# Synchronisation of the FFN-input evacuation (the xf stage) between ScalarE, VectorE and GpSimd

A Trainium2 kernel in raw Bass, reviewed for correctness before it was run.

## The reference

~~~python
import numpy as np
import jax
import jax.numpy as jnp
def _softmax(x, axis=-1):
    return jax.nn.softmax(x, axis=axis)
def _gelu(x):
    return jax.nn.gelu(x, approximate=True)
def _silu(x):
    return jax.nn.silu(x)
def _sigmoid(x):
    return jax.nn.sigmoid(x)
def _layernorm(x, axis=-1, eps=1e-05):
    m = jnp.mean(x, axis=axis, keepdims=True)
    v = jnp.var(x, axis=axis, keepdims=True)
    return (x - m) / jnp.sqrt(v + eps)
def _scatter_add(tgt, idx, src, axis=0):
    return tgt.at[idx].add(src)
def _segment_sum(src, seg, n):
    return jax.ops.segment_sum(src, seg, n)
kernel_name = 'mk_cond_seq_d2_seqx_r4_4821d2'
def setup_inputs(seed: int=0):
    np.random.seed(seed)
    _w = jnp.asarray
    def _rec_inputs():
        import jax
        import jax.numpy as jnp
        _rk = jax.random.key(seed)
        x = -0.0003929 + 0.9999 * jax.random.normal(jax.random.fold_in(_rk, 1), (8, 512, 256), jnp.float32)
        _lenS = 512 - jax.random.randint(jax.random.fold_in(_rk, 7), (8,), 0, max(1, 512 // 4) + 1, jnp.int32)
        _lenS2 = 512 - jax.random.randint(jax.random.fold_in(_rk, 8), (8,), 0, max(1, 512 // 4) + 1, jnp.int32)
        cond_256 = -0.0209273 + 1.04763 * jax.random.normal(jax.random.fold_in(_rk, 11), (8, 64), jnp.float32)
        return (x, cond_256)
    x, cond_256 = _rec_inputs()
    def _L0_cond_setup():
        import jax, jax.numpy as jnp
        import numpy as np
        EPS = 1e-06
        def act_quant(x):
            scale = 127.0 / jnp.clip(jnp.max(jnp.abs(x), axis=-1, keepdims=True), 1e-05, None)
            return jnp.clip(jnp.round(x * scale), -128.0, 127.0) / scale
        def weight_quant(w):
            scale = 1.0 / jnp.clip(jnp.mean(jnp.abs(w)), 1e-05, None)
            return jnp.clip(jnp.round(w * scale), -1.0, 1.0) / scale
        key = jax.random.key(seed)
        k0, k1, k2, k3, k4 = jax.random.split(key, 5)
        B, S, D, FF, C = (4, 1024, 256, 1024, 64)
        return {'x': jax.random.normal(k0, (B, S, D), jnp.float32), 'cond': jax.random.normal(k1, (B, C), jnp.float32), 'norm_w': jax.random.normal(k2, (D, C), jnp.float32) * 0.02, 'up_w': jax.random.normal(k3, (2 * FF, D), jnp.float32) * 0.02, 'down_w': jax.random.normal(k4, (D, FF), jnp.float32) * 0.02}
    _L0_cond_all = _L0_cond_setup()
    _L0_cond_in = {k: v for k, v in _L0_cond_all.items() if k in ('norm_w', 'up_w', 'down_w')}
    del _L0_cond_all
    def _L1_cond_setup():
        import jax, jax.numpy as jnp
        import numpy as np
        from math import sqrt
        D_MODEL = 256
        N_HEADS = 16
        D_T = 64
        D_HID = 4 * D_MODEL
        EPS = 1e-06
        def _rmsnorm(x):
            return x * jax.lax.rsqrt(jnp.mean(x * x, axis=-1, keepdims=True) + EPS)
        def _ada_rmsnorm(x, t, gamma_w, beta_w):
            gamma = (t @ gamma_w.T)[:, None, :]
            beta = (t @ beta_w.T)[:, None, :]
            return gamma * _rmsnorm(x) + beta
        def _attention(x, W_q, W_k, W_v, W_o):
            b, l, dm = x.shape
            d_head = dm // N_HEADS
            scale = sqrt(N_HEADS / dm)
            def split(y):
                return y.reshape(b, l, N_HEADS, d_head).transpose(0, 2, 1, 3)
            q = split(x @ W_q.T)
            k = split(x @ W_k.T)
            v = split(x @ W_v.T)
            attn = jax.nn.softmax(scale * jnp.einsum('bnqd,bnkd->bnqk', q, k), axis=-1)
            o = jnp.einsum('bnqk,bnkd->bnqd', attn, v)
            o = o.transpose(0, 2, 1, 3).reshape(b, l, dm)
            return o @ W_o.T
        def _swiglu(x, gate_w, hidden_w, out_w, out_b):
            return jax.nn.silu(x @ gate_w.T) * (x @ hidden_w.T) @ out_w.T + out_b
        key = jax.random.key(seed)
        ks = jax.random.split(key, 16)
        s = 0.02
        inp = {'x': jax.random.normal(ks[0], (4, 512, D_MODEL), dtype=jnp.float32), 't': jax.random.normal(ks[1], (4, D_T), dtype=jnp.float32), 'attn_gamma_w': jax.random.normal(ks[2], (D_MODEL, D_T), dtype=jnp.float32) * s, 'attn_beta_w': jax.random.normal(ks[3], (D_MODEL, D_T), dtype=jnp.float32) * s, 'W_q': jax.random.normal(ks[4], (D_MODEL, D_MODEL), dtype=jnp.float32) * s, 'W_k': jax.random.normal(ks[5], (D_MODEL, D_MODEL), dtype=jnp.float32) * s, 'W_v': jax.random.normal(ks[6], (D_MODEL, D_MODEL), dtype=jnp.float32) * s, 'W_o': jax.random.normal(ks[7], (D_MODEL, D_MODEL), dtype=jnp.float32) * s, 'attn_alpha_w': jax.random.normal(ks[8], (D_MODEL, D_T), dtype=jnp.float32) * s, 'ffn_gamma_w': jax.random.normal(ks[9], (D_MODEL, D_T), dtype=jnp.float32) * s, 'ffn_beta_w': jax.random.normal(ks[10], (D_MODEL, D_T), dtype=jnp.float32) * s, 'gate_w': jax.random.normal(ks[11], (D_HID, D_MODEL), dtype=jnp.float32) * s, 'hidden_w': jax.random.normal(ks[12], (D_HID, D_MODEL), dtype=jnp.float32) * s, 'out_w': jax.random.normal(ks[13], (D_MODEL, D_HID), dtype=jnp.float32) * s, 'out_b': jnp.zeros((D_MODEL,), dtype=jnp.float32), 'ffn_alpha_w': jax.random.normal(ks[14], (D_MODEL, D_T), dtype=jnp.float32) * s}
        return inp
    _L1_cond_all = _L1_cond_setup()
    _L1_cond_in = {k: v for k, v in _L1_cond_all.items() if k in ('attn_gamma_w', 'attn_beta_w', 'W_q', 'W_k', 'W_v', 'W_o', 'attn_alpha_w', 'ffn_gamma_w', 'ffn_beta_w', 'gate_w', 'hidden_w', 'out_w', 'out_b', 'ffn_alpha_w')}
    del _L1_cond_all
    return {'x': x, 'cond_256': cond_256, 'L0_cond_norm_w': _L0_cond_in['norm_w'], 'L0_cond_up_w': _L0_cond_in['up_w'], 'L0_cond_down_w': _L0_cond_in['down_w'], 'L1_cond_attn_gamma_w': _L1_cond_in['attn_gamma_w'], 'L1_cond_attn_beta_w': _L1_cond_in['attn_beta_w'], 'L1_cond_W_q': _L1_cond_in['W_q'], 'L1_cond_W_k': _L1_cond_in['W_k'], 'L1_cond_W_v': _L1_cond_in['W_v'], 'L1_cond_W_o': _L1_cond_in['W_o'], 'L1_cond_attn_alpha_w': _L1_cond_in['attn_alpha_w'], 'L1_cond_ffn_gamma_w': _L1_cond_in['ffn_gamma_w'], 'L1_cond_ffn_beta_w': _L1_cond_in['ffn_beta_w'], 'L1_cond_gate_w': _L1_cond_in['gate_w'], 'L1_cond_hidden_w': _L1_cond_in['hidden_w'], 'L1_cond_out_w': _L1_cond_in['out_w'], 'L1_cond_out_b': _L1_cond_in['out_b'], 'L1_cond_ffn_alpha_w': _L1_cond_in['ffn_alpha_w']}
def reference(x, cond_256, L0_cond_norm_w, L0_cond_up_w, L0_cond_down_w, L1_cond_attn_gamma_w, L1_cond_attn_beta_w, L1_cond_W_q, L1_cond_W_k, L1_cond_W_v, L1_cond_W_o, L1_cond_attn_alpha_w, L1_cond_ffn_gamma_w, L1_cond_ffn_beta_w, L1_cond_gate_w, L1_cond_hidden_w, L1_cond_out_w, L1_cond_out_b, L1_cond_ffn_alpha_w):
    import jax
    import jax.numpy as jnp
    def _L0_cond_ref(x, cond, norm_w, up_w, down_w):
        import jax, jax.numpy as jnp
        import numpy as np
        EPS = 1e-06
        def act_quant(x):
            scale = 127.0 / jnp.clip(jnp.max(jnp.abs(x), axis=-1, keepdims=True), 1e-05, None)
            return jnp.clip(jnp.round(x * scale), -128.0, 127.0) / scale
        def weight_quant(w):
            scale = 1.0 / jnp.clip(jnp.mean(jnp.abs(w)), 1e-05, None)
            return jnp.clip(jnp.round(w * scale), -1.0, 1.0) / scale
        scale = cond @ norm_w.T + 1.0
        ms = jnp.mean(x * x, axis=-1, keepdims=True)
        h = x * (scale[:, None, :] * jax.lax.rsqrt(ms + EPS))
        u = h @ up_w.T
        val, gate = jnp.split(u, 2, axis=-1)
        h = val * jax.nn.gelu(gate, approximate=False)
        hq = h + jax.lax.stop_gradient(act_quant(h) - h)
        wq = down_w + jax.lax.stop_gradient(weight_quant(down_w) - down_w)
        y = hq @ wq.T
        return y + x
    def _L1_cond_ref(x, t, attn_gamma_w, attn_beta_w, W_q, W_k, W_v, W_o, attn_alpha_w, ffn_gamma_w, ffn_beta_w, gate_w, hidden_w, out_w, out_b, ffn_alpha_w):
        import jax, jax.numpy as jnp
        import numpy as np
        from math import sqrt
        D_MODEL = 256
        N_HEADS = 16
        D_T = 64
        D_HID = 4 * D_MODEL
        EPS = 1e-06
        def _rmsnorm(x):
            return x * jax.lax.rsqrt(jnp.mean(x * x, axis=-1, keepdims=True) + EPS)
        def _ada_rmsnorm(x, t, gamma_w, beta_w):
            gamma = (t @ gamma_w.T)[:, None, :]
            beta = (t @ beta_w.T)[:, None, :]
            return gamma * _rmsnorm(x) + beta
        def _attention(x, W_q, W_k, W_v, W_o):
            b, l, dm = x.shape
            d_head = dm // N_HEADS
            scale = sqrt(N_HEADS / dm)
            def split(y):
                return y.reshape(b, l, N_HEADS, d_head).transpose(0, 2, 1, 3)
            q = split(x @ W_q.T)
            k = split(x @ W_k.T)
            v = split(x @ W_v.T)
            attn = jax.nn.softmax(scale * jnp.einsum('bnqd,bnkd->bnqk', q, k), axis=-1)
            o = jnp.einsum('bnqk,bnkd->bnqd', attn, v)
            o = o.transpose(0, 2, 1, 3).reshape(b, l, dm)
            return o @ W_o.T
        def _swiglu(x, gate_w, hidden_w, out_w, out_b):
            return jax.nn.silu(x @ gate_w.T) * (x @ hidden_w.T) @ out_w.T + out_b
        a_alpha = (t @ attn_alpha_w.T)[:, None, :]
        x = x + a_alpha * _attention(_ada_rmsnorm(x, t, attn_gamma_w, attn_beta_w), W_q, W_k, W_v, W_o)
        f_alpha = (t @ ffn_alpha_w.T)[:, None, :]
        return x + f_alpha * _swiglu(_ada_rmsnorm(x, t, ffn_gamma_w, ffn_beta_w), gate_w, hidden_w, out_w, out_b)
    x = _L0_cond_ref(x, cond_256, L0_cond_norm_w, L0_cond_up_w, L0_cond_down_w)
    x = _L1_cond_ref(x, cond_256, L1_cond_attn_gamma_w, L1_cond_attn_beta_w, L1_cond_W_q, L1_cond_W_k, L1_cond_W_v, L1_cond_W_o, L1_cond_attn_alpha_w, L1_cond_ffn_gamma_w, L1_cond_ffn_beta_w, L1_cond_gate_w, L1_cond_hidden_w, L1_cond_out_w, L1_cond_out_b, L1_cond_ffn_alpha_w)
    return x
_drawn_inputs = setup_inputs
def setup_inputs(seed=0):
    import zlib
    import numpy as np
    out = dict(_drawn_inputs(seed))
    spreads = {'L1_cond_out_b': (0.0, 0.1)}
    factors = {}
    for name, (base, spread) in spreads.items():
        noise = np.random.default_rng([zlib.crc32(name.encode()), seed]).standard_normal(out[name].shape)
        drawn = base * np.exp(spread * noise) if base else spread * noise
        out[name] = jnp.asarray(drawn.astype(out[name].dtype))
    for name, factor in factors.items():
        out[name] = (out[name] * factor).astype(out[name].dtype)
    return out
~~~

## The kernel before

This version failed with a data race:

~~~text
PsumBankConflict: PSUM bank conflict (core 0): Activation READ(bank3) and the earlier DVE READ(bank3) both use PSUM bank 3, partitions 0-31, and nothing orders them: the earlier instruction is DVE instruction #565 and engine Activation is only synchronized with DVE instructions through #562. Two engines may not access one 2048-byte PSUM bank within the same 32-partition quadrant at the same time, reads included and whether or not their bytes overlap (here partitions 0-127 on DVE and 0-127 on Activation): the bank is one single-ported RAM per partition and the hardware does not arbitrate. On trn2 the NEFF runs to completion and NRT reports TRAINIUM_NC_ERROR_TYPE_PSUM_COLLISION (NRT_EXEC_COMPLETED_WITH_ERR, code 1004), a colliding read can return corrupted data and a colliding Activation or DVE write is mostly dropped; measured for every pairing of a PE write, an Activation read or write and a DVE read or write in one block, clean across quadrants and across banks. Order the two with a semaphore wait, or put them on different banks. (neuron-cc's scheduler fences such pairs, in a pass concourse does not run; Tile serializes the accesses to each PSUM bank.)
[cut]
~~~

Parts that the change does not touch are left out, as marked.

~~~python
import concourse.bass as bass
from concourse import mybir
from contextlib import ExitStack
def cond_seq_kernel(nc, x_tok, xT, condT, vec_wT, up_wT, down_wT, wqT, wkT, wvT, woT, gate_wT, hidden_wT,
                    out_wT, out_b, out):
    f32 = mybir.dt.float32
    f32r = mybir.dt.float32r
    bf16 = mybir.dt.bfloat16
    ALU = mybir.AluOpType
    ACT = mybir.ActivationFunctionType
    AX = mybir.AxisListType
    P = 128
    B = condT.shape[1]
    C = condT.shape[0]
    D = vec_wT.shape[2]
    KD = D // P
    S = xT.shape[0] * P // B
    T = S // P
    FF = down_wT.shape[0]
    KF = FF // P
    NH = gate_wT.shape[1] // P
    HD = 16
    G = 4
    J = 4
    GP = G // 2
    W = 512
    EPS = 1e-6
    ROUND = 1.5 * 2.0 ** 23
    QMAX = 127.0
    PARTS = ((0, 0), (0, 1), (1, 0))
    ROWS = 3 * HD
    SROWS = ROWS + 2
    ctx = ExitStack()
    with ctx:
        def sb(stack, name, shape, dt=f32, side="left"):
            return stack.enter_context(nc.sbuf_tensor(name, shape, dt, side=side))
        def sem(name):
            return ctx.enter_context(nc.semaphore(name))
        def dram(name, shape):
            return nc.dram_tensor(name, shape, f32, kind="Internal").ap()
# ... lines 41 to 43 left out
        single = [ctx.enter_context(nc.psum_tensor(f"bank{i}", [P, W], f32)) for i in range(6)]
        raw_pair = ctx.enter_context(nc.psum_tensor("raw_pair", [P, 2, W], f32))
# ... lines 46 to 106 left out
        WO = 3
        CHUNKS = [slice(FF, FF + W), slice(0, W), slice(FF + W, FF + 2 * W), slice(W, 2 * W)]
# ... lines 109 to 146 left out
        fbias_loaded = sem("fbias_loaded")
        pair_full = [sem("bank_a_full"), sem("bank_b_full")]
        pair_free = [sem("bank_a_free"), sem("bank_b_free")]
        q_in_high = sem("q_in_high")
        q_in_low = sem("q_in_low")
        f_in_high = sem("f_in_high")
        f_in_low = sem("f_in_low")
        qk_high = sem("qk_high")
# ... lines 155 to 219 left out
        UP, TURN, DOWN, NORM, STORE = 1, 3, 3, 4, 5
        STEPS = B * T + STORE
# ... lines 222 to 550 left out
        PIECES = [(n, part) for n in range(7) for part in range((1, 1, 1, 1, 4, 4, 4)[n])]
        def pieces_at(n):
            return [i for i in range(len(PIECES)) if n == (3 + i if i < 2 else 5 + (i - 2) // 2)]
        XA_AT, SPLIT_AT, ONES_AT, QK_AT, STACK_AT = 11, 13, (15, 16), (16, 17), 19
        RAWS_AT, XA_NEXT_AT = 23, 17
        def raws_before(n):
            return (n - RAWS_AT,) if 0 <= n - RAWS_AT < AHEAD else ()
        STACK_SP = [(0, half, r) for half in range(2) for r in range(ROWS // HD)] + [(1, half, 0) for half in range(2)]
# ... lines 559 to 666 left out
        SOFTMAX_SCALE = HD ** -0.5
        HALF = T // 2
        RAWS = 2 * T
        AHEAD = RAWS + 3
        HALVES = 2 * G * T
        SHIFTS = 8 * 16
        STACK = 12 * 16
        RESERVED = NH - 2
# ... lines 675 to 678 left out
        PROJECTION = [(a, m, k) for k in range(KD) for a, m in PARTS]
        def qk_pe(pe, c, m, w, use, bank=None):
# ... lines 681 to 684 left out
            for i, (a, wp, k) in enumerate(PROJECTION):
                last = nc.tensor.matmul(bank[:], weight[wp][:, k, m * P:(m + 1) * P], xa_part[a][:, k, :],
                                        start=(i == 0), stop=(i == 5))
            last.then_inc(pair_full[w], 1)
        def qk_act(act, m, w, use, bank=None):
            bank = ab[w] if bank is None else bank
            act.wait_ge(pair_full[w], use + 1)
            nc.scalar.activation(staging(m, w)[0], bank[:], ACT.Copy, scale=SOFTMAX_SCALE if w == 0 else 1.0) \
                .then_inc(qk_high, 1)
# ... lines 694 to 702 left out
                          .bitcast(f32), staging(m, w)[part][64 * half:64 * half + 64, :].bitcast(f32)) \
                .then_inc(stacked[m], 16)
        def stack_sp(sp, m, uses, scores=None, all_rows=False):
            for w in range(2):
                sp.wait_ge(pair_free[w], credited(pair_free[w], uses[w] + 1))
                if scores is not None:
                    sp.wait_ge(score_full, scores)
                for r in range(ROWS // HD - (2 if w == 1 and not all_rows else 0)):
                    for half in range(2):
                        stack_dma(sp, m, w, half, r)
        def stack_act(act, m, half, use, scores=None):
            act.wait_ge(pair_free[1], credited(pair_free[1], use + 1))
            if scores is not None:
                act.wait_ge(score_full, scores)
            for r in range(ROWS // HD - 2, ROWS // HD):
                stack_dma(act, m, 1, half, r)
        def v_pe(pe, c, m, use):
            pe.wait_ge(q_in_low, credited(q_in_low, c + 1))
            pe.wait_ge(pair_free[m], credited(pair_free[m], use))
            for t in range(HALF):
                tok = (m * HALF + t) * P
                for i, (a, wp, k) in enumerate(PROJECTION):
                    last = nc.tensor.matmul(ab[m][:, t * D:(t + 1) * D], xa_part[a][:, k, tok:tok + P],
                                            wv[wp][:, k, :], start=(i == 0), stop=(i == 5))
            last.then_inc(pair_full[m], 1)
        def v_act(act, c, m, use):
            act.wait_ge(pv_done, credited(pv_done, c * 16))
            act.wait_ge(pair_full[m], use + 1)
            nc.scalar.activation(v_ext[:, m * HALF:(m + 1) * HALF, :, 0:HD],
                                 ab[m][:].rearrange("p (t h d) -> p t h d", t=HALF, d=HD), ACT.Copy) \
                .then_inc(pair_free[m], 1)
        def raw_at(b, n):
            return b + n // (RAWS * G), n % (RAWS * G) // RAWS, n % RAWS
        def raw_pe(pe, b, g, e, half):
            slot, qt = 2 * g + e // T, e % T
            if half == 1:
                if e == 0 and g % 2 == 0:
                    pe.wait_ge(stacked[g // 2], (b + 1) * STACK)
                pe.wait_ge(raw_read, credited(raw_read, b * (RAWS * G) + (RAWS * g + e)))
            rows = slice(64 * half, 64 * half + ROWS)
            mm = nc.tensor.matmul(raw_pair[:, half, :], q_stack[rows, slot, qt * P:(qt + 1) * P],
                                  k_stack[rows, slot, :], start=True, stop=True)
            if half == 0:
                mm.then_inc(raw_full, 1)
        def maximum_dve(dve, b, g, e):
            dve.wait_ge(raw_full, b * (RAWS * G) + (RAWS * g + e + 1))
            nc.vector.reduce_max(rowmax[:, e:e + RAWS + 1:RAWS], raw_pair[:], AX.X).then_inc(raw_read, 1)
        def shift_dve(dve, b, g):
            n = J * T
            dve.wait_ge(raw_read, credited(raw_read, b * (RAWS * G) + RAWS * (g + 1)))
            nc.vector.tensor_scalar(shift[:, 0:n], rowmax[:], -1.0, None, ALU.mult).then_inc(shift_high, 1)
            dve.wait_ge(shift_high, b * G + (g + 1))
            nc.vector.scalar_tensor_tensor(shift[:, n:2 * n], rowmax[:], -1.0, shift[:, 0:n].bitcast(f32), ALU.mult,
                                           ALU.subtract).then_inc(shift_low, 1)
            dve.wait_ge(shift_low, b * G + (g + 1))
            dve.wait_ge(shift_loaded, credited(shift_loaded, (b * G + g) * SHIFTS))
            nc.vector.transpose(shift_rows[:], shift[:].bitcast(f32)).then_inc(shift_turned, 1)
        def shift_sp(sp, b, g):
            sp.wait_ge(shift_turned, b * G + (g + 1))
            for part in range(2):
                row = ROWS + part
                dst = q_stack[row:row + 65:64, 2 * g:2 * g + 2, :].rearrange("h s (q i r) -> h s q i r", q=T, r=32)
                for i in range(P // 32):
                    first = 32 * i + J * T * part
                    sp.dma_start(dst[:, :, :, i, :].bitcast(f32), shift_rows[first:first + J * T, :]) \
                        .then_inc(shift_loaded, 16)
        def score_pe(pe, b, g, kt, j):
            half, slot = j % 2, 2 * g + j // 2
            c = 16 * g + J * kt + j
            pe.wait_ge(exp_done, credited(exp_done, b * 64 + (c - 2 if c >= 3 else 0)))
            if kt == 0 and j == 0:
                pe.wait_ge(shift_loaded, credited(shift_loaded, (b * G + (g + 1)) * SHIFTS))
            rows = slice(64 * half, 64 * half + SROWS)
            nc.tensor.matmul(score_bank[c % 3][:], k_stack[rows, slot, kt * P:(kt + 1) * P], q_stack[rows, slot, :],
                             start=True, stop=True).then_inc(score_full, 1)
        def exp_act(act, b, g, kt, j):
            if j == 0:
                act.wait_ge(pv_done, credited(pv_done, b * 16 + (4 * g + kt - 1)))
            c = 16 * g + J * kt + j
            act.wait_ge(score_full, b * 64 + (c + 1))
            nc.scalar.activation(probs[:, (kt % 2) * J + j, :], score_bank[c % 3][:], ACT.Exp).then_inc(exp_done, 1)
        def values_pe(pe, b, g, kt, v_use=None):
            if v_use is not None:
                m = kt // HALF
                pe.wait_ge(pair_free[m], credited(pair_free[m], v_use[m] + 1))
            pe.wait_ge(exp_done, credited(exp_done, b * 64 + (16 * g + J * (kt + 1))))
            if kt == 0:
                pe.wait_ge(o_read, credited(o_read, b * G + g))
            for j in range(J):
                last = nc.tensor.matmul(o_bank[32 * j:32 * j + HD + 1, :], v_ext[:, kt, J * g + j, :],
                                        probs[:, (kt % 2) * J + j, :], start=(kt == 0), stop=(kt == T - 1))
            last.then_inc(pv_done, 1)
        def normalise_dve(dve, b, g):
            sums_dve(dve, b, g)
            divide_dve(dve, b, g)
            turn_dve(dve, b, g // 2)
        def sums_dve(dve, b, g):
            dve.wait_ge(pv_done, credited(pv_done, b * 16 + 4 * (g + 1)))
            nc.vector.transpose(o_tok[:], o_bank[:]).then_inc(o_read, 1)
        def divide_dve(dve, b, g):
            blocks = o_tok[:].rearrange("p (q d) -> p q d", d=32)
            dve.wait_ge(o_read, credited(o_read, b * G + (g + 1)))
            nc.vector.reciprocal(inv_sum[:], blocks[:, :, HD:HD + 1]).then_inc(norm_steps, 1)
            dve.wait_ge(norm_steps, b * (2 * G) + (2 * g + 1))
            pairs = o_pair[:].rearrange("p (q e d) -> p q e d", e=2, d=HD)
            nc.vector.tensor_tensor(pairs[:, :, g % 2, :], blocks[:, :, 0:HD],
                                    inv_sum[:].broadcast_to([P, S // 32, HD]), ALU.mult).then_inc(norm_steps, 1)
        def turn_dve(dve, b, gp):
            dve.wait_ge(norm_steps, b * (2 * G) + (4 * gp + 4))
            dve.wait_ge(on_low, credited(on_low, b * GP + gp))
            nc.vector.transpose(o_sb[:], o_pair[:]).then_inc(on_done, 1)
        def normalise_act(act, b, gp, wo_use=None):
            act.wait_ge(on_done, b * GP + (gp + 1))
            if wo_use is not None:
                act.wait_ge(pair_free[1], credited(pair_free[1], wo_use + 1))
            nc.scalar.activation(split[:, gp, :], o_sb[:], ACT.Copy).then_inc(on_high, 1)
        def normalise_pool(pool, b, gp):
            pool.wait_ge(on_high, b * GP + (gp + 1))
            nc.gpsimd.tensor_tensor(split[:, 4 + gp, :], o_sb[:], split[:, gp, :].bitcast(f32), ALU.subtract) \
                .then_inc(on_low, 1)
        def bank_view(m):
            return ab[m][:].rearrange("p (t n) -> p t n", t=HALF)
        def halves(tile, m):
            return tile[:, m * HALF:(m + 1) * HALF, :]
        def by_tiles(tile):
            return tile[:].rearrange("p (t n) -> p t n", t=HALF)
        def wo_pe(pe, c, t, use):
            m = t // HALF
            if t == 0:
                pe.wait_ge(on_low, credited(on_low, c * GP + GP))
            if t % HALF == 0:
                pe.wait_ge(pair_free[m], credited(pair_free[m], use))
            steps = [(a, wp, gp) for gp in range(GP) for a, wp in PARTS]
            for i, (a, wp, gp) in enumerate(steps):
                last = nc.tensor.matmul(ab[m][:, (t % HALF) * D:(t % HALF + 1) * D],
                                        split[:, 4 * a + gp, t * P:(t + 1) * P], wo[wp][:, gp, :],
                                        start=(i == 0), stop=(i == len(steps) - 1))
            if t % HALF == HALF - 1:
                last.then_inc(pair_full[m], 1)
        def wo_dve(dve, c, m, use):
            dve.wait_ge(aalpha_loaded, (c + 1) * 16)
            dve.wait_ge(pair_full[m], use + 1)
            dve.wait_ge(y_done, credited(y_done, 2 * c - 1 + m))
            nc.vector.tensor_tensor(by_tiles(scratch[m]), bank_view(m),
                                    aalpha[:].unsqueeze(1).broadcast_to([P, HALF, D]), ALU.mult) \
                .then_inc(pair_free[m], 1)
        def x2_dve(dve, c, m, use, rows=None):
            dve.wait_ge(x1_loaded, (c + 1) * 16)
            if rows is None:
                dve.wait_ge(y_stored[m], credited(y_stored[m], c * 16))
            dve.wait_ge(pair_free[m], credited(pair_free[m], use + 1))
            nc.vector.tensor_tensor(halves(rows or x2, m), halves(x1_in, m), by_tiles(scratch[m]), ALU.add) \
                .then_inc(x2_done[m], 1)
        def squares_act(act, c, m, rows=None):
            act.wait_ge(x2_done[m], credited(x2_done[m], c + 1))
            for t in range(m * HALF, (m + 1) * HALF):
                last = nc.scalar.activation(scratch[m][:, (t % HALF) * D:(t % HALF + 1) * D], (rows or x2)[:, t, :],
                                            ACT.Square,
                                            accum_out=ss3[:, t:t + 1])
            last.then_inc(square3_done, 1)
        def mean_dve(dve, c):
            dve.wait_ge(square3_done, 2 * c + 2)
            nc.vector.tensor_scalar(ms3[:], ss3[:], 1.0 / D, EPS, ALU.mult, ALU.add).then_inc(ms3_done, 1)
        def rstd_pool(pool, c):
            pool.wait_ge(ms3_done, c + 1)
            nc.gpsimd.tensor_tensor(rstd3[:], ms3[:], minus_half[:], ALU.pow).then_inc(rstd3_done, 1)
        def normed_rows(t):
            return x1_in[:, t, :]
        def last_normed_rows(t):
            return x_in[:, t, :, :].rearrange("p k n -> p (k n)")
        def normed_dve(dve, c, rows=None, normed=None):
            dve.wait_ge(rstd3_done, c + 1)
            for t in range(HALF):
                last = nc.vector.tensor_scalar((normed or normed_rows)(t), (rows or x2)[:, t, :], rstd3[:, t:t + 1], None, ALU.mult)
            last.then_inc(xn3_done, 1)
        def normed_act(act, c, rows=None, normed=None):
            act.wait_ge(rstd3_done, c + 1)
            for t in range(HALF, T):
                last = nc.scalar.activation((normed or normed_rows)(t), (rows or x2)[:, t, :], ACT.Copy,
                                            scale=rstd3[:, t:t + 1])
            last.then_inc(xn3_done, 1)
        def bias_pool(pool, c, rows=None):
            pool.wait_ge(fbias_loaded, (c + 1) * 16)
            pool.wait_ge(xn3_done, 2 * c + 2)
            rows = rows or x2
            nc.gpsimd.tensor_tensor(rows[:], rows[:], fbias[:].unsqueeze(1).broadcast_to([P, T, D]), ALU.add) \
                .then_inc(x2_biased, 1)
        def xf_pe(pe, c, use, normed=None):
            pe.wait_ge(xn3_done, 2 * c + 2)
            for k in range(KD):
                pe.wait_ge(pair_free[k], credited(pair_free[k], use[k]))
                for t in range(T):
                    last = nc.tensor.transpose(ab[k][:, t * P:(t + 1) * P], (normed or normed_rows)(t)[:, k * P:(k + 1) * P],
                                               ident[:])
                last.then_inc(pair_full[k], 1)
        def affine_dve(dve, c):
            nc.vector.tensor_copy(affine[:], par[:, c, FGAM:FGAM + 2 * KD]).then_inc(affine_ready, 1)
        def xf_dve(dve, c, use, splits):
            dve.wait_ge(q_in_low, credited(q_in_low, splits))
            dve.wait_ge(affine_ready, c + 1)
            dve.wait_ge(pair_full[0], use[0] + 1)
            nc.vector.tensor_scalar(x_in[:, :, 0, :], ab[0][:].rearrange("p (t n) -> p t n", t=T),
                                    affine[:, 0:1], affine[:, KD:KD + 1], ALU.mult, ALU.add).then_inc(pair_free[0], 1)
        def xf_act(act, c, use, splits):
            act.wait_ge(affine_ready, c + 1)
            for k in range(KD):
                act.wait_ge(pair_full[k], use[k] + 1)
                nc.scalar.activation(xf_part[0][:, k, :], ab[k][:], ACT.Identity,
                                     bias=affine[:, KD + k:KD + k + 1], scale=affine[:, k:k + 1]) \
                    .then_inc(f_in_high, 1)
            act.wait_ge(q_in_low, credited(q_in_low, splits))
            nc.scalar.activation(x_in[:, :, 1, :], ab[1][:].rearrange("p (t n) -> p t n", t=T), ACT.Identity,
                                 bias=affine[:, KD + 1:KD + 2], scale=affine[:, 1:2]).then_inc(pair_free[1], 1)
        def xf_pool(pool, c, use):
            for k in range(KD):
                pool.wait_ge(f_in_high, KD * c + (k + 1))
                pool.wait_ge(pair_free[k], credited(pair_free[k], use[k] + 1))
                nc.gpsimd.tensor_tensor(xf_part[1][:, k, :].rearrange("p (t n) -> p t n", t=T), x_in[:, :, k, :],
                                        xf_part[0][:, k, :].rearrange("p (t n) -> p t n", t=T).bitcast(f32),
                                        ALU.subtract).then_inc(f_in_low, 1)
        def work_bank(n, f, spare):
            return psum[n] if spare and f % 2 == 1 else ab[n]
        def hidden_pe(pe, c, n, f, use, spare=False):
            pe.wait_ge(f_in_high, KD * (c + 1))
            pe.wait_ge(pair_free[n], credited(pair_free[n], use + (max(f - 1, 0) if spare else f)))
            weight = (gate_w, hidden_w)[n]
            for i, (a, wp, k) in enumerate([(a, wp, k) for a, wp in PARTS for k in range(KD)]):
                if n == 0 and f == 0 and a == 1:
                    pe.wait_ge(f_in_low, credited(f_in_low, KD * c + (k + 1)))
                last = nc.tensor.matmul(work_bank(n, f, spare)[:], weight[wp][:, k, f * P:(f + 1) * P], xf_part[a][:, k, :],
                                        start=(i == 0), stop=(i == 5))
            last.then_inc(pair_full[n], 1)
        def gate_act(act, c, f, use, spare=False):
            act.wait_ge(pair_full[0], use + (f + 1))
            if f > 0:
                act.wait_ge(pair_free[1], credited(pair_free[1], use + f))
            nc.scalar.activation(scratch[0][:], work_bank(0, f, spare)[:], ACT.Tanh, scale=0.5).then_inc(tanh_done, 1)
        def gate_dve(dve, c, f, spare=False):
            dve.wait_ge(tanh_done, c * NH + (f + 1))
            nc.vector.scalar_tensor_tensor(scratch[0][:], scratch[0][:], 1.0, work_bank(0, f, spare)[:], ALU.add, ALU.mult) \
                .then_inc(pair_free[0], 1)
        def product_dve(dve, c, f, use, spare=False):
            dve.wait_ge(pair_free[0], credited(pair_free[0], use + (f + 1)))
            dve.wait_ge(prod_low, credited(prod_low, c * NH + f))
            dve.wait_ge(pair_full[1], use + (f + 1))
            nc.vector.scalar_tensor_tensor(scratch[1][:], scratch[0][:], 0.5, work_bank(1, f, spare)[:], ALU.mult, ALU.mult) \
                .then_inc(pair_free[1], 1)
        def product_act(act, c, f, use, staged):
            if f == RESERVED:
                act.wait_ge(stacked[1], staged * STACK)
            act.wait_ge(pair_free[1], credited(pair_free[1], use + (f + 1)))
            nc.scalar.activation(hid[0][:, f, :], scratch[1][:], ACT.Copy).then_inc(prod_high, 1)
        def product_pool(pool, c, f):
            pool.wait_ge(prod_high, c * NH + (f + 1))
            nc.gpsimd.tensor_tensor(hid[1][:, f, :], scratch[1][:], hid[0][:, f, :].bitcast(f32), ALU.subtract) \
                .then_inc(prod_low, 1)
        def out_pe(pe, c, t, half, use):
            m = t // HALF
            if half == 0 and t % HALF == 0:
                pe.wait_ge(pair_free[m], credited(pair_free[m], use))
            pe.wait_ge(prod_low, credited(prod_low, c * NH + NH // 2 * (half + 1)))
            steps = [(a, wp, f) for f in range(NH) for a, wp in PARTS]
            n = len(steps) // 2
            for i in range(half * n, half * n + n):
                a, wp, f = steps[i]
                last = nc.tensor.matmul(ab[m][:, (t % HALF) * D:(t % HALF + 1) * D], hid[a][:, f, t * P:(t + 1) * P],
                                        out_w[wp][:, f, :], start=(i == 0), stop=(i == len(steps) - 1))
            if t % HALF == HALF - 1 and half == 1:
                last.then_inc(pair_full[m], 1)
        def out_dve(dve, c, m, use):
            dve.wait_ge(fscale_loaded, (c + 1) * 16)
            dve.wait_ge(prod_low, credited(prod_low, c * NH + NH))
            dve.wait_ge(pair_full[m], use + 1)
            nc.vector.tensor_tensor(by_tiles(scratch[m]), bank_view(m),
                                    fscale[:].unsqueeze(1).broadcast_to([P, HALF, D]), ALU.mult).then_inc(pair_free[m], 1)
        def out_pool(pool, c, m, use):
            pool.wait_ge(x2_biased, c + 1)
            pool.wait_ge(pair_free[m], credited(pair_free[m], use + 1))
            nc.gpsimd.tensor_tensor(halves(x2, m), halves(x2, m), by_tiles(scratch[m]), ALU.add).then_inc(y_done, 1)
        WO_AT, XF_AT, FFN_AT, OUT_AT = 2, 6, 8, 24
        QK0_AT, TO_STACK = (4, 5), 16
        OUT_PIECES = ([(0, 0)], [(2, 0)], [(0, 1)], [(1, 0)], [(1, 1)], [(2, 1)], [(3, 0)], [(3, 1)])
        LAST_PIECES = 5
        def plan(ffn, following):
            table = [[] for _ in range(HALVES)]
            table[0] = [("qk", 1, 0), ("qk", 1, 1)]
            table[1] = [("v", 0), ("v", 1)]
            if following:
                for w in range(2):
                    table[QK0_AT[w]] = [("qk", 0, w)]
            if ffn:
                table[WO_AT] = [("wo", 0), ("wo", 1)]
                table[WO_AT + 1] = [("wo", 2), ("wo", 3)]
                table[XF_AT] = [("xf",)]
                for f in range(NH):
                    table[FFN_AT + 2 * f] = [("gate", f)]
                    table[FFN_AT + 2 * f + 1] = [("hidden", f)]
                for n, pieces in enumerate(OUT_PIECES if following else OUT_PIECES[:LAST_PIECES]):
                    table[OUT_AT + n] = [("out", t, half) for t, half in pieces]
            return table
        def uses(ffn, following):
            order = ["qk1", "v"] + ["wo"] * ffn + ["qk0"] * (following > 0) + ["xf"] * ffn
            at = {stage: (n, n) for n, stage in enumerate(order)}
            n = len(order)
            at["hidden"] = n
            at["out"] = n + NH
            return at, (n + NH + 1 if ffn else n)
        def both(u, stage):
            return tuple(u + n for n in stage)
        FILL = 3
        FILL_FIRST, FILL_NEXT = 3, QK0_AT[1] + 2
        def fill_pe(pe, h, u, at):
            if h == FILL_FIRST:
                pe.wait_ge(pair_free[0], credited(pair_free[0], u + at["v"][0] + 1))
            if h == FILL_NEXT:
                pe.wait_ge(pair_free[0], credited(pair_free[0], u + at["qk0"][0] + 1))
            for i in range(FILL):
                nc.tensor.matmul(ab[0][:], wo[0][:, i % GP, 0:P], wo[1][:, 0:2, :].rearrange("p g n -> p (g n)"),
                                 start=(i == 0), stop=(i == FILL - 1))
        BEFORE = 1
        USES_FIRST, USES_LOOP = uses(False, 2)[1], uses(True, 2)[1]
        def last_of(b, g):
            return (b, g - 1) if g > 0 else (b - 1, G - 1)
        def excursion_pe(pe, b, h, following):
            g, kt = h // 2 // T, h // 2 % T
            rb, rg, e = raw_at(b, h + AHEAD)
            raws = following or h + AHEAD < RAWS * G
            for x in range(2):
                score_pe(pe, b, g, kt, 2 * (h % 2) + x)
                if raws:
                    raw_pe(pe, rb, rg, e, 1 - x)
        def pe_batch(pe, b, u, ffn, following):
            table, at = plan(ffn, following), uses(ffn, following)[0]
            for h in range(HALVES):
                excursion_pe(pe, b, h, following)
                n = h // 2
                if h % 2 == 0 and (n > 0 or ffn):
                    pb, pg = last_of(b, n // T) if n % T == 0 else (b, n // T)
                    values_pe(pe, pb, pg, (n - 1) % T, both(u, at["v"]) if n in (1, 1 + HALF) else None)
                if not ffn and not table[h] and h % 2 == 1:
                    fill_pe(pe, h, u, at)
                for p in table[h]:
                    if p[0] == "qk":
                        qk_pe(pe, b if p[1] == 1 else b + 1, p[1], p[2], u + at[f"qk{p[1]}"][p[2]])
                    elif p[0] == "v":
                        v_pe(pe, b, p[1], u + at["v"][p[1]])
                    elif p[0] == "wo":
                        wo_pe(pe, b - 1, p[1], u + at["wo"][p[1] // HALF])
                    elif p[0] == "xf":
                        xf_pe(pe, b - 1, both(u, at["xf"]))
                    elif p[0] == "out":
                        out_pe(pe, b - 1, p[1], p[2], u + at["out"])
                    else:
                        hidden_pe(pe, b - 1, 0 if p[0] == "gate" else 1, p[1], u + at["hidden"])
        def act_batch(act, b, u, ffn, following):
            table, at = plan(ffn, following), uses(ffn, following)[0]
            for h in range(HALVES):
                g, kt = h // 2 // T, h // 2 % T
                done = table[h - 1] if h > 0 else []
                for p in done:
                    if p[0] == "gate":
                        gate_act(act, b - 1, p[1], u + at["hidden"])
                    elif p[0] == "qk" and p[1:] != (1, 0):
                        qk_act(act, p[1], p[2], u + at[f"qk{p[1]}"][p[2]])
                for x in range(2):
                    exp_act(act, b, g, kt, 2 * (h % 2) + x)
                for p in done:
                    if p[0] == "hidden":
                        product_act(act, b - 1, p[1], u + at["hidden"], b + 1)
                if h == 0:
                    qk_act(act, 1, 0, u + at["qk1"][0])
                if ffn and h == 1:
                    normalise_act(act, b - 1, GP - 1)
                if h in (1, 2):
                    v_act(act, b, h - 1, u + at["v"][h - 1])
                if following and h == 2:
                    split_xa_act(act, b + 1)
                if g == 2 and h % 8 == 2:
                    normalise_act(act, b, 0, u + at["wo"][1] if ffn else None)
                for m in range(2):
                    if ffn and h == WO_AT + 1 + m:
                        squares_act(act, b - 1, m)
                if ffn and h == WO_AT + 2:
                    normed_act(act, b - 1)
                if ffn and h == XF_AT:
                    xf_act(act, b - 1, both(u, at["xf"]), b + 2 if following else b + 1)
                if following and h in (TO_STACK, TO_STACK + 1):
                    stack_act(act, 0, h - TO_STACK, u + at["qk0"][1], b * 64 + 32)
        def dve_batch(dve, b, u, ffn, following):
            table, at = plan(ffn, following), uses(ffn, following)[0]
            for h in range(HALVES + 1):
                g = h // 2 // T
                done = table[h - 1] if h > 0 else []
                for p in done:
                    if p in (("qk", 1, 1), ("qk", 0, 1)):
                        qk_dve(dve, p[1], 1, 4 * b + (2 if p[1] == 1 else 4))
                    elif p[0] == "wo" and p[1] % HALF == HALF - 1:
                        wo_dve(dve, b - 1, p[1] // HALF, u + at["wo"][p[1] // HALF])
                        if p[1] == T - 1:
                            x2_dve(dve, b - 1, 1, u + at["wo"][1])
                    elif p[0] == "hidden":
                        product_dve(dve, b - 1, p[1], u + at["hidden"])
                    elif p[0] == "out" and p[1] % HALF == HALF - 1 and p[2] == 1:
                        out_dve(dve, b - 1, p[1] // HALF, u + at["out"])
                if ffn and h == WO_AT + 3:
                    affine_dve(dve, b - 1)
                    mean_dve(dve, b - 1)
                    normed_dve(dve, b - 1)
                if h < HALVES and (following or h + AHEAD < RAWS * G):
                    rb, rg, e = raw_at(b, h + AHEAD)
                    maximum_dve(dve, rb, rg, e)
                    if e == RAWS - 1:
                        shift_dve(dve, rb, rg)
                if ffn and h == WO_AT + 1:
                    x2_dve(dve, b - 1, 0, u + at["wo"][0])
                if ffn and h == XF_AT:
# ... lines 1119 to 1193 left out
        END = BEFORE + USES_FIRST + (B - 2) * USES_LOOP + uses(True, 0)[1]
        LAST_OUT = BEFORE + USES_FIRST + (B - 2) * USES_LOOP + uses(True, 0)[0]["out"]
        LAST_BANKS = (psum[2], psum[5], psum[6], psum[7])
# ... lines 1197 to 1322 left out
def kernel(x, cond_256, L0_cond_norm_w, L0_cond_up_w, L0_cond_down_w, L1_cond_attn_gamma_w, L1_cond_attn_beta_w,
# ... lines 1324 to 1347 left out
    args = [nc.dram_tensor(name, a.shape, mybir.dt.from_np(a.dtype), kind="ExternalInput").ap()
            for name, a in arrays.items()]
    out = nc.dram_tensor("out", x.shape, mybir.dt.float32, kind="ExternalOutput").ap()
# ... lines 1351 to 1354 left out
~~~

## The change

The xf stage takes the transposed, normalised rows out of two PSUM banks. ScalarE writes the rounded high part, an fp32 copy goes to `x_in`, and GpSimd subtracts the two to get the low part. The change makes VectorE's copy out of bank `ab[0]` start only after ScalarE has read that bank, by waiting on `f_in_high` instead of `pair_full[0]`. GpSimd's own wait on `f_in_high` is then dropped, because `pair_free[k]` already implies it.

~~~diff
--- before.py
+++ after.py
@@ -899,9 +899,9 @@
             nc.vector.tensor_copy(affine[:], par[:, c, FGAM:FGAM + 2 * KD]).then_inc(affine_ready, 1)
         def xf_dve(dve, c, use, splits):
             dve.wait_ge(q_in_low, credited(q_in_low, splits))
             dve.wait_ge(affine_ready, c + 1)
-            dve.wait_ge(pair_full[0], use[0] + 1)
+            dve.wait_ge(f_in_high, KD * c + 1)
             nc.vector.tensor_scalar(x_in[:, :, 0, :], ab[0][:].rearrange("p (t n) -> p t n", t=T),
                                     affine[:, 0:1], affine[:, KD:KD + 1], ALU.mult, ALU.add).then_inc(pair_free[0], 1)
         def xf_act(act, c, use, splits):
             act.wait_ge(affine_ready, c + 1)
@@ -914,9 +914,8 @@
             nc.scalar.activation(x_in[:, :, 1, :], ab[1][:].rearrange("p (t n) -> p t n", t=T), ACT.Identity,
                                  bias=affine[:, KD + 1:KD + 2], scale=affine[:, 1:2]).then_inc(pair_free[1], 1)
         def xf_pool(pool, c, use):
             for k in range(KD):
-                pool.wait_ge(f_in_high, KD * c + (k + 1))
                 pool.wait_ge(pair_free[k], credited(pair_free[k], use[k] + 1))
                 nc.gpsimd.tensor_tensor(xf_part[1][:, k, :].rearrange("p (t n) -> p t n", t=T), x_in[:, :, k, :],
                                         xf_part[0][:, k, :].rearrange("p (t n) -> p t n", t=T).bitcast(f32),
                                         ALU.subtract).then_inc(f_in_low, 1)
~~~

## The check

The check is the build for the chip, then a run in the instruction-level simulator with its race detector on. The run must end, and the outputs must be finite and agree with the reference within bounds. The ways it can end:

A. it passes
B. a data race: two accesses to the same memory (SBUF, PSUM or DRAM) that nothing orders, a PSUM bank conflict among them
C. a semaphore race: a wait that different increments can meet, or an increment or clear that is not ordered with a wait and can change what the wait sees
D. deadlock or hang: instructions wait on each other for ever, whether the build finds the cycle, the simulator stops, or the run times out
E. NaN or inf turns up in an output or on the way
F. wrong values: finite, but they differ from the reference by more than the check allows
G. a read of memory that was never written or still holds another tile's data, or an access out of bounds
H. the build refuses the kernel: no space, an operand or instruction that the hardware rules do not allow, or a check of the builder such as low-precision accumulation
I. the chip stops the program with an error

## The review, before the run

**The reported conflict.** `LAST_BANKS`, the spare banks and the message together place `ab[0]` on bank 3. After one PE fill, only the xf stage has ScalarE and VectorE reading that bank with nothing between them. The other ScalarE/VectorE pairs visible here go through `tanh_done`, or through a fresh PE fill with `pair_full`/`pair_free`. The PSUM page of the Trainium skill says that two reads on one bank and quadrant also collide, so an order is required.

**`ab[0]` after the change.**
- PE's k=0 transposes signal `pair_full[0]`. ScalarE waits for it, reads, and does `.then_inc(f_in_high, 1)`.
- VectorE waits with `dve.wait_ge(f_in_high, KD * c + 1)`, then reads and increments `pair_free[0]`.
- PE's arrival reaches VectorE through ScalarE, so the dropped `pair_full[0]` wait is still implied.
- The next PE write is `hidden_pe` n=0 f=0. It waits for `f_in_high` at `KD * (c + 1)` and for `pair_free[0]`, so both reads are finished.

**`ab[1]`.** Only ScalarE reads it, twice. The second read increments `pair_free[1]`, and PE's next fill waits for that.

**Counts.** Only `xf_act` is seen to increment `f_in_high`, KD=2 per batch. Before batch c it stands at 2c, so 2c+1 is met exactly by that batch's k=0 activation. For c=0 the value is 1, and for c=7 it is 15 after 14 earlier increments. There is one producer, in order, and no clear is visible.

**GpSimd, k=0.** It reads `xf_part[0][:, 0, :]` (ScalarE) and `x_in[:, :, 0, :]` (VectorE). `pair_free[0]` comes from the VectorE instruction that followed the `f_in_high` wait, so both writes are covered.

**GpSimd, k=1.** `pair_free[1]` is on ScalarE's last xf activation, issued after the k=1 high part on the same engine. Completion in order on ScalarE is already relied on by `last.then_inc(square3_done, 1)`.

**Overshoot.** Later increments of `pair_free[0]` and `pair_free[1]` need PE to finish `hidden_pe` groups. The first group waits for `f_in_low` from this same GpSimd code. The wait therefore cannot be met by a later use.

**Deadlock.** The new edge makes VectorE wait for ScalarE's k=0 read. The old error states that ScalarE reached that read while synchronised only through VectorE #562, and the xf copy is #565. ScalarE therefore needs nothing from `xf_dve` or later. By code, ScalarE before xf at h=6 needs, among others:
- `score_full` and `pv_done`;
- `affine_ready`, from VectorE at h=5;
- `pair_full[0]`, for which PE needs `xn3_done`, `raw_read` for the h=5 maximum, and the bank's earlier release.

The h=6 `maximum_dve` comes before `xf_dve` on VectorE, so no cycle closes.

**`x_in` reuse.** Both writers still wait for `q_in_low` before writing. In the last batch `x_in` also holds the normalised rows that PE transposes. Slice k=0 is overwritten only after the k=0 transposes, because ScalarE waited for `pair_full[0]`. Slice k=1 is overwritten only after `pair_full[1]`.

**Numerics.** ScalarE's affine has a single fused rounding, while VectorE does a multiply and then an add. The low part is `x_in` minus the stored high part, so the two still sum to VectorE's fp32 value. No arithmetic changed.

**Shapes and build rules.** Access patterns and dtypes are untouched. `KD * c + 1` has the same form as the wait GpSimd used before.

**Least trusted place.** The hidden tail and the hidden load of the next `x_in` deserve the least trust. The tail must call `xf_act` before anything on ScalarE that depends on `xf_dve`. The load must wait for GpSimd's read of `x_in`. The old run stopped before it could exercise all of this. The diff touches neither, and `hidden_pe` needs the same `f_in_high` counts in the tail.

Chances: A 0.82, B 0.08, C 0.02, D 0.03, E 0.01, F 0.02, G 0.01, H 0.01, I 0.00.

Forecast: A

## The result

The version failed with a data race.

~~~text
RaceCondition: Single-core race (core 0)
WRITE(o_tok) without proper synchronization with prior op READ(o_tok) which is DVE instruction #1143, but this WRITE is only synchronized with DVE instructions through #1142.
Prior Instruction I-9821 : DVE TensorTensor wait:S[norm_steps]>=61 out=[dt.float32@o_pair_set:[[512, 128], [32, 16], [1, 16]]] in=[dt.float32@o_tok_set:[[512, 128], [32, 16], [1, 16]], dt.float32@inv_sum_set:[[16, 128], [1, 16], [0, 16]]] op=AluOpType.mult  update:S[norm_steps]++1
Current Instruction I-9827 : DVE StreamTranspose wait:S[pv_done]>=130 out=[dt.float32@o_tok_set:[[512, 128], [1, 512]]] in=[dt.float32@bank5_set:[[512, 128], [1, 512]]]  update:S[o_read]++1
~~~

## The repair

A later version passed the same check. Against the failing version:

~~~diff
--- before.py
+++ after.py
@@ -791,18 +791,20 @@
             for j in range(J):
                 last = nc.tensor.matmul(o_bank[32 * j:32 * j + HD + 1, :], v_ext[:, kt, J * g + j, :],
                                         probs[:, (kt % 2) * J + j, :], start=(kt == 0), stop=(kt == T - 1))
             last.then_inc(pv_done, 1)
         def normalise_dve(dve, b, g):
             sums_dve(dve, b, g)
             divide_dve(dve, b, g)
             turn_dve(dve, b, g // 2)
         def sums_dve(dve, b, g):
+            if g > 0:
+                dve.wait_ge(norm_steps, b * (2 * G) + 2 * g)
             dve.wait_ge(pv_done, credited(pv_done, b * 16 + 4 * (g + 1)))
             nc.vector.transpose(o_tok[:], o_bank[:]).then_inc(o_read, 1)
         def divide_dve(dve, b, g):
             blocks = o_tok[:].rearrange("p (q d) -> p q d", d=32)
             dve.wait_ge(o_read, credited(o_read, b * G + (g + 1)))
             nc.vector.reciprocal(inv_sum[:], blocks[:, :, HD:HD + 1]).then_inc(norm_steps, 1)
             dve.wait_ge(norm_steps, b * (2 * G) + (2 * g + 1))
             pairs = o_pair[:].rearrange("p (q e d) -> p q e d", e=2, d=HD)
             nc.vector.tensor_tensor(pairs[:, :, g % 2, :], blocks[:, :, 0:HD],
~~~

## Why

**The two instructions.** `norm_steps` gains two per head group, so 2·G = 8 per batch. The prior instruction waits for `norm_steps` at 61, and the wait in `divide_dve` is `b * (2 * G) + (2 * g + 1)`. Only b=7, g=2 gives 61 (56 + 5). It is that group's multiply, which reads `o_tok` and raises `norm_steps` to 62. The next `sums_dve` on VectorE is b=7, g=3. Its formula gives 7·16 + 16 = 128 before `credited`. The printed 130 fits a start credit of two, but the body of `credited` is left out.

**The fault.** `sums_dve` overwrites the single `o_tok` after only one wait, the one on `pv_done`. No line of it waits for the previous group's multiply. The detector does not count VectorE's program order as completion. The multiply's own wait at 61 covers the reciprocal, which fits "through #1142". The multiply itself is #1143.

**Why only here.**
- From g=1 to g=2, `turn_dve` waits for `norm_steps` at b·8 + 4. From g=3 to the next batch, it waits at b·8 + 8. Both are the exact count after the previous multiply.
- From an even g to an odd one there is no such wait. Cover can come from VectorE's own later waits, such as the one on `raw_read` in `shift_dve` or on `pair_free[0]` in `product_dve`, or round through other engines. A later `maximum_dve` raises `raw_read`, PE waits for that in `raw_pe`, and PE then raises `pv_done`. The messages' "through" wording treats a later VectorE completion as covering earlier ones.
- In the last batch the maxima run only while `h + AHEAD < RAWS * G`, that is h + 11 < 32, so they stop after h=20. PE drops `raw_pe` by the same condition.
- PE finishes the values of g=2 at h=24, so that group's multiply comes after the last maximum. For g=3, PE waits for `o_read`, which g=2's transpose raised before the reciprocal. The `out_pe` waits rest on gate and product work that the report implies came before the multiply. So `pv_done` carries nothing as late as the multiply back to VectorE, and no visible VectorE wait after the multiply does either.
- From g=0 to g=1 in that batch, maxima still run until h=20, so the round trip covers it.

**The reviewed change.** It does not cause this. The xf stage for c=6 stands at h=6. The stage for c=7 needs `on_low`, hence the finished g=3. Neither lies between the two instructions. The run went from the old stop at DVE #565 to past #1143 without reporting bank 3 again. The `o_tok` fault was already in the kernel, and the earlier failure ended the run before it.

**The repair.** For g > 0, `sums_dve` now waits for `norm_steps` at `b * (2 * G) + 2 * g`. At b=7, g=3 that is 62, the value the multiply reaches. Every visible increment of `norm_steps` is on VectorE, and the next is g=3's reciprocal, which comes after the wait. So only the multiply can meet it. The producer is earlier in the same queue, so the wait cannot deadlock. It is a real ordering and a cure, and the later version passed.

At g=2 the wait repeats what `turn_dve` already gives. At g=0 none is needed, for the same reason. The repair has no other lines.

**Not settled.** The lines that place `sums_dve` and `divide_dve` in the batch and in the tail are left out. The round-trip account is therefore drawn from the visible waits and is not read from a trace.

## On a chip

The evidence does not settle this: the Trainium skill's VectorE page reports stale data for a same-engine read after a write with no semaphore, but it gives no measurement of a write after a read such as this one. If the transpose did overtake the multiply, group 2's output would take in values of group 3, which by the code would be wrong numbers with no error. Both instructions are on one in-order queue, and the transpose also waits for PE to finish group 3.

## The review in hindsight

The review kept its hunt to the xf stage and to other accesses of its PSUM banks. Its account of the xf order fits the run, which went past the old conflict. The step that went wrong is "The old run stopped before it could exercise all of this. The diff touches neither". It rightly said that code beyond the old stop was untested, then named only `x_in` and the call order in the tail, and took untouched code as likely sound at 0.82.

A buffer-by-buffer pass over the printed helpers would have reached `o_tok`. It has one copy. It is written in `sums_dve` after a wait on `pv_done` only, and last read by a multiply whose increment is awaited directly, before the next write, in no visible line but `turn_dve`, once per two groups. That leaves g=2 to g=3 dependent on some other chain. The printed condition `following or h + AHEAD < RAWS * G` shows the maxima stopping at h=20 in the last batch, while group 2's values end at h=24.

The left-out schedule hides exactly where `sums_dve` stands, so certainty was not available. The missing direct wait was in plain view.

## What to carry to other kernels

When a failure stops a run early, the code after that point is untested, so a fix for the first report says nothing about the rest. For each single-copy buffer, look for a wait on its last reader before the next write, even when both are on one engine. Where the cover comes through other engines, check the last trip of the loop, because the work that carried it may have ended there.
